# Causal masking and piece layout of the attention row-maximum pass, moved between TensorE and VectorE

A Trainium2 kernel in raw Bass, reviewed for correctness before it was run.

## The reference

~~~python
import numpy as np
import jax
import jax.numpy as jnp
def _softmax(x, axis=-1):
    return jax.nn.softmax(x, axis=axis)
def _gelu(x):
    return jax.nn.gelu(x, approximate=True)
def _silu(x):
    return jax.nn.silu(x)
def _sigmoid(x):
    return jax.nn.sigmoid(x)
def _layernorm(x, axis=-1, eps=1e-05):
    m = jnp.mean(x, axis=axis, keepdims=True)
    v = jnp.var(x, axis=axis, keepdims=True)
    return (x - m) / jnp.sqrt(v + eps)
def _scatter_add(tgt, idx, src, axis=0):
    return tgt.at[idx].add(src)
def _segment_sum(src, seg, n):
    return jax.ops.segment_sum(src, seg, n)
kernel_name = 'mk_seq_postln_d1_jaxref_r8_01cee5'
def setup_inputs(seed: int=0):
    np.random.seed(seed)
    _w = jnp.asarray
    def _L0_attn_setup():
        import jax, jax.numpy as jnp
        import numpy as np
        H, NS = (16, 8)
        key = jax.random.key(seed)
        ks = jax.random.split(key, 8)
        B, S, Dm = (1, 256, 256)
        hd = Dm // H
        return {'hidden_states': jax.random.normal(ks[0], (B, S, Dm), jnp.float32), 'Wq': jax.random.normal(ks[1], (Dm, Dm), jnp.float32) * 0.02, 'Wk': jax.random.normal(ks[2], (Dm, Dm), jnp.float32) * 0.02, 'Wv': jax.random.normal(ks[3], (Dm, Dm), jnp.float32) * 0.02, 'Wo': jax.random.normal(ks[4], (Dm, Dm), jnp.float32) * 0.02, 'splat_positions': jax.random.normal(ks[5], (H, NS, hd), jnp.float32) * 0.02, 'splat_directions': jax.random.normal(ks[6], (H, NS, hd), jnp.float32) * 0.02, 'splat_log_scales': jnp.full((H, NS), np.float32(np.log(0.8)), jnp.float32), 'splat_log_amplitudes': jnp.full((H, NS), np.float32(-np.log(NS)), jnp.float32), 'directional_strength': jnp.float32(0.4), 'position_sensitivity': jnp.float32(0.3), 'gsa_strength': jnp.float32(-4.0)}
    _L0_attn_in = _L0_attn_setup()
    def _L0_ffn_setup():
        import jax, jax.numpy as jnp
        import numpy as np
        def _sparsify_2to4(h):
            B, S, I = h.shape
            g = h.reshape(B, S, I // 4, 4)
            a = jnp.abs(g)
            _, idx = jax.lax.top_k(a, 2)
            pos = jnp.arange(4)
            mask = (pos == idx[..., 0:1]) | (pos == idx[..., 1:2])
            return (g * mask.astype(g.dtype)).reshape(B, S, I)
        key = jax.random.key(seed)
        k1, k2, k3, k4 = jax.random.split(key, 4)
        B, S, H, I = (4, 256, 256, 1024)
        x = jax.random.normal(k1, (B, S, H), dtype=jnp.float32)
        w_gate = jax.random.normal(k2, (H, I), dtype=jnp.float32) / np.sqrt(H)
        w_up = jax.random.normal(k3, (H, I), dtype=jnp.float32) / np.sqrt(H)
        w_down = jax.random.normal(k4, (I, H), dtype=jnp.float32) / np.sqrt(I)
        return {'x': x, 'w_gate': w_gate, 'w_up': w_up, 'w_down': w_down}
    _L0_ffn_in = _L0_ffn_setup()
    _d = {'L0_attn_hidden_states': _L0_attn_in['hidden_states'], 'L0_attn_Wq': _L0_attn_in['Wq'], 'L0_attn_Wk': _L0_attn_in['Wk'], 'L0_attn_Wv': _L0_attn_in['Wv'], 'L0_attn_Wo': _L0_attn_in['Wo'], 'L0_attn_splat_positions': _L0_attn_in['splat_positions'], 'L0_attn_splat_directions': _L0_attn_in['splat_directions'], 'L0_attn_splat_log_scales': _L0_attn_in['splat_log_scales'], 'L0_attn_splat_log_amplitudes': _L0_attn_in['splat_log_amplitudes'], 'L0_attn_directional_strength': _L0_attn_in['directional_strength'], 'L0_attn_position_sensitivity': _L0_attn_in['position_sensitivity'], 'L0_attn_gsa_strength': _L0_attn_in['gsa_strength'], 'L0_ffn_w_gate': _L0_ffn_in['w_gate'], 'L0_ffn_w_up': _L0_ffn_in['w_up'], 'L0_ffn_w_down': _L0_ffn_in['w_down']}
    _x0 = _d['L0_attn_hidden_states']
    _d['L0_attn_hidden_states'] = jax.random.normal(jax.random.fold_in(jax.random.key(seed), 1), (1, 1024, 256), dtype=_x0.dtype)
    del _x0
    return _d
def reference(L0_attn_hidden_states, L0_attn_Wq, L0_attn_Wk, L0_attn_Wv, L0_attn_Wo, L0_attn_splat_positions, L0_attn_splat_directions, L0_attn_splat_log_scales, L0_attn_splat_log_amplitudes, L0_attn_directional_strength, L0_attn_position_sensitivity, L0_attn_gsa_strength, L0_ffn_w_gate, L0_ffn_w_up, L0_ffn_w_down):
    def _L0_attn_ref(hidden_states, Wq, Wk, Wv, Wo, splat_positions, splat_directions, splat_log_scales, splat_log_amplitudes, directional_strength, position_sensitivity, gsa_strength):
        import jax, jax.numpy as jnp
        import numpy as np
        H, NS = (16, 8)
        B, S, Dm = hidden_states.shape
        Hn, Ns, hd = splat_positions.shape
        def heads(x):
            return x.reshape(B, S, Hn, hd).transpose(0, 2, 1, 3)
        q = heads(hidden_states @ Wq.T)
        k = heads(hidden_states @ Wk.T)
        v = heads(hidden_states @ Wv.T)
        scores = jnp.einsum('bhid,bhjd->bhij', q, k) / jnp.sqrt(jnp.float32(hd))
        mask = jnp.tril(jnp.ones((S, S), bool))
        neg = jnp.finfo(scores.dtype).min
        def out_proj(attn):
            o = jnp.einsum('bhij,bhjd->bhid', attn, v)
            return o.transpose(0, 2, 1, 3).reshape(B, S, Dm) @ Wo.T
        std_out = out_proj(jax.nn.softmax(jnp.where(mask, scores, neg), axis=-1))
        scales = jnp.exp(splat_log_scales)
        amps = jnp.exp(splat_log_amplitudes)
        dirn = splat_directions / (jnp.linalg.norm(splat_directions, axis=-1, keepdims=True) + 1e-08)
        def splat_feats(x):
            diff = x[:, :, :, None, :] - splat_positions[None, :, None, :, :]
            gauss = jnp.exp(-0.5 * jnp.sum(diff * diff, -1) / (scales ** 2)[None, :, None, :])
            dirp = jnp.tanh(jnp.einsum('bhsnd,hnd->bhsn', diff, dirn))
            return (gauss, dirp)
        qg, qd = splat_feats(q)
        kg, kd = splat_feats(k)
        amp_b = amps[None, :, None, :]
        splat_attn = jnp.einsum('bhin,bhjn->bhij', amp_b * qg, kg) + directional_strength * jnp.einsum('bhin,bhjn->bhij', amp_b * qg * qd, kg * kd)
        gsa_scores = scores + position_sensitivity * splat_attn
        gsa_out = out_proj(jax.nn.softmax(jnp.where(mask, gsa_scores, neg), axis=-1))
        blend = jnp.minimum(jnp.float32(0.03), jax.nn.sigmoid(gsa_strength) * 0.15)
        return (1.0 - blend) * std_out + blend * gsa_out
    def _L0_ffn_ref(x, w_gate, w_up, w_down):
        import jax, jax.numpy as jnp
        import numpy as np
        def _sparsify_2to4(h):
            B, S, I = h.shape
            g = h.reshape(B, S, I // 4, 4)
            a = jnp.abs(g)
            _, idx = jax.lax.top_k(a, 2)
            pos = jnp.arange(4)
            mask = (pos == idx[..., 0:1]) | (pos == idx[..., 1:2])
            return (g * mask.astype(g.dtype)).reshape(B, S, I)
        h = jax.nn.silu(jnp.einsum('bsh,hi->bsi', x, w_gate)) * jnp.einsum('bsh,hi->bsi', x, w_up)
        h_sparse = _sparsify_2to4(h)
        return jnp.einsum('bsi,ih->bsh', h_sparse, w_down)
    x = L0_attn_hidden_states
    x = _layernorm(x + _L0_attn_ref(x, L0_attn_Wq, L0_attn_Wk, L0_attn_Wv, L0_attn_Wo, L0_attn_splat_positions, L0_attn_splat_directions, L0_attn_splat_log_scales, L0_attn_splat_log_amplitudes, L0_attn_directional_strength, L0_attn_position_sensitivity, L0_attn_gsa_strength), axis=-1)
    x = _layernorm(x + _L0_ffn_ref(x, L0_ffn_w_gate, L0_ffn_w_up, L0_ffn_w_down), axis=-1)
    return x
_drawn_inputs = setup_inputs
def setup_inputs(seed=0):
    import zlib
    import numpy as np
    out = dict(_drawn_inputs(seed))
    spreads = {'L0_attn_splat_log_scales': (-0.2231435477733612, 0.6),
     'L0_attn_splat_log_amplitudes': (-2.079441547393799, 0.6)}
    factors = {'L0_attn_Wq': 8.0,
     'L0_attn_Wk': 8.0,
     'L0_attn_Wv': 3.762,
     'L0_attn_Wo': 3.835,
     'L0_attn_splat_positions': 8.0,
     'L0_attn_splat_directions': 8.0}
    for name, (base, spread) in spreads.items():
        noise = np.random.default_rng([zlib.crc32(name.encode()), seed]).standard_normal(out[name].shape)
        drawn = base * np.exp(spread * noise) if base else spread * noise
        out[name] = jnp.asarray(drawn.astype(out[name].dtype))
    for name, factor in factors.items():
        out[name] = (out[name] * factor).astype(out[name].dtype)
    return out
~~~

## The kernel before

This version passed the check below.

Parts that the change does not touch are left out, as marked.

~~~python
from contextlib import ExitStack
import concourse.bass as bass
from concourse import mybir
F32 = mybir.dt.float32
F32R = mybir.dt.float32r
BF16 = mybir.dt.bfloat16
ALU = mybir.AluOpType
ACT = mybir.ActivationFunctionType
AX = mybir.AxisListType.X
P = 128
BANK = 512
EPS = 1e-5
MASKED = -1e30
def build_kernel(nc, X, WQ, WK, WV, WO, POS, DIR, LSC, LAM, DST, PSE, GSA, WG, WU, WD, OUT):
    _, S, D = X.shape
    H, NS, HD = POS.shape
    I = WG.shape[1]
    T = S // P
    KC = D // P
    PAIRS = H // KC
    HPC = H // KC
    G = S // BANK
    TPG = BANK // P
    SPL = 2 * NS
    assert KC == 2 and SPL == HD and HPC * HD == P and G == 2
    ROWS = 3 * (HD + SPL)
    MROW = ROWS
    SROWS = ROWS + 4
    NB = 3
    NP = 3
    SETS = I // (4 * P)
    HC = I // P
    SCALE = float(HD) ** -0.5
    steps = [(p, g, kt) for p in range(PAIRS) for g in range(G) for kt in range(TPG * (g + 1))]
    SPP = len(steps) // PAIRS
    def q_offset(g, kt):
        return max(0, kt - TPG * g) * P
    HALF = BANK // 2
    def score_parts(g, kt):
        d = q_offset(g, kt)
        if kt < TPG * g:
            cut = [(0, BANK, 0, BANK, None)]
        elif d == 0:
            cut = [(0, HALF, 0, HALF, d), (HALF, HALF, HALF, BANK, None)]
        elif d < HALF:
            cut = [(d, HALF, d, d + HALF, d), (HALF, HALF, d + HALF, BANK, None)]
        else:
            cut = [(HALF, HALF, d, BANK, d)]
        return [(hh, v, *part) for hh in range(KC) for part in cut
                for v in ([(0, 1)] if part[1] <= HALF else [(0,), (1,)])]
    parts = [score_parts(g, kt) for _, g, kt in steps]
    parts_by = [sum(len(x) for x in parts[:s]) for s in range(len(steps) + 1)]
    def row_pieces(i):
        if i == 0:
            return [(0, HALF, P)]
        rest = (i - 1) * P
        wide = rest if rest <= BANK else (BANK if rest % HALF == 0 else rest - HALF)
        return ([((i - 1) * P, HALF, HALF)] + ([(0, max(wide, HALF), wide)] if rest else [])
                + ([(wide, HALF, HALF)] if rest > wide else []))
    PIECES = max(len(row_pieces(i)) for i in range(T))
    def row_items(p):
        return [("max", p, hh, i, c, v, nv) for hh in range(KC) for i in range(T)
                for c, piece in enumerate(row_pieces(i))
                for v, nv in (((0, 2),) if piece[1] <= HALF else ((0, 1), (1, 1)))]
    per_pair = len(row_items(0))
    cost_t = [BANK - min(q_offset(g, kt), BANK // 2) for _, g, kt in steps]
    stream = [it for p in range(PAIRS) for it in row_items(p)]
    cost_m = [nv * row_pieces(i)[c][1] for _, _, _, i, c, _, nv in stream]
    NR = 4
    NSC = 7 - NR
    LEAD = 10
    TURN_LAG = 4
    before = (stream[:per_pair] + [("rows", 0)] + stream[per_pair:per_pair + TURN_LAG] + [("turn_max", 0)]
              + stream[per_pair + TURN_LAG:per_pair + LEAD])
    at_step = [[] for _ in steps]
    sent = per_pair + LEAD
    total_t, total_m = float(sum(cost_t)), float(sum(cost_m))
    m_start, run_t = float(sum(cost_m[:sent])), 0.0
    run_m = m_start
    turn_in = -1
    for s in range(len(steps)):
        run_t += cost_t[s]
        here = at_step[s]
        while sent < len(stream) and run_m - m_start < run_t * total_m / total_t:
            here.append(stream[sent])
            run_m += cost_m[sent]
# ... lines 87 to 90 left out
            elif turn_in > 0:
                turn_in -= 1
                if turn_in == 0:
                    here.append(("turn_max", sent // per_pair - 1))
        if sent == len(stream) and turn_in > 0:
            turn_in = 0
            at_step[s + 1].append(("turn_max", PAIRS - 1))
# ... lines 98 to 100 left out
        if p == PAIRS - 1 and g == 1:
            here += {2: [("at", 0), ("at", 1)], 3: [("wo", 0), ("wo", 1)], 6: [("yt", 0), ("yt", 1)]}.get(kt, [])
        if g == 0 and kt == 3 and p > 0:
            here.append(("turn_out", p - 1, 1))
    assert sent == len(stream) and turn_in <= 0
    after = [("turn_out", PAIRS - 1, 1)]
    vector_items = before + [it for here in at_step for it in here] + after
    ring = [it for it in vector_items if it[0] != "rows"]
    ring_at = {it: r for r, it in enumerate(ring)}
    last_steps = (PAIRS - 1) * SPP
    few = len(ring) - len([it for here in at_step[last_steps:] + [after] for it in here if it[0] != "rows"])
    ring_bank = [r % NR if r < few else r % (NR // 2) for r in range(len(ring))]
    score_bank = [NR + n % NSC if n < parts_by[last_steps] else (NR // 2 + n % (NSC + NR // 2))
                  for n in range(parts_by[-1])]
    def latest(banks, end, bank):
        return max([n + 1 for n in range(end) if banks[n] == bank], default=0)
    with ExitStack() as ctx:
        def sem(name):
            return ctx.enter_context(nc.semaphore(name))
        def sb(name, shape, dt, own=ctx, **kw):
            return own.enter_context(nc.sbuf_tensor(name, shape, dt, **kw))
        ps = ctx.enter_context(nc.psum_tensor("ps", [P, 8, BANK], F32))
        x_sb = sb("x_sb", [P, T, D], F32)
        ident = sb("ident", [P, P], F32)
        ident_bf = sb("ident_bf", [P, P], BF16)
        causal = sb("causal", [P, P], BF16)
        wo_hi = sb("wo_hi", [P, KC, D], F32R)
        wo_lo = sb("wo_lo", [P, KC, D], F32R)
        vx = sb("vx", [P, T, H, 32], F32)
        attn = sb("attn", [P, T, D], F32)
        o_sb = sb("o_sb", [P, 2, BANK], F32)
        mpart = sb("mpart", [P, PIECES, T, KC, 2], F32)
        mdiff = sb("mdiff", [P, 2, KC, T], F32)
        mrow = sb("mrow", [P, 2, 2, KC, T], F32)
        m_t = sb("m_t", [64, 2, P], F32)
        rec = sb("rec", [P, 16], F32)
        rw = sb("rw", [P, 16], F32)
        otmp = sb("otmp", [P, TPG, KC, 2, HD], F32)
        sc = sb("sc", [P, 8], F32)
        blend = sb("blend", [P, 8, 2], F32)
        par = sb("par", [P, 2 * HD + 2], F32)
        spread_rows = sb("spread_rows", [P, KC, HPC, 2, NS], F32)
        spar = sb("spar", [P, KC, 2 * HD + 2], F32)
        spl = spar[:, :, 0:2 * HD].rearrange("p c (j d) -> p c j d", j=2)
# ... lines 145 to 150 left out
        rstd = sb("rstd", [P, T, 3], F32)
        first = ExitStack()
        k_st = [sb("k_st0", [P, KC, S], F32R, first)]
        q_st = [sb("q_st0", [P, KC, S], F32R, first)]
        s_st = [sb("s_st0", [P, KC, S], F32R, first)]
        right = ExitStack()
        base_hi = [sb(f"base_hi{n}", [P, KC, S], F32R, right, side="right") for n in "qk"]
# ... lines 158 to 230 left out
        TURNED = 6
# ... lines 232 to 235 left out
        A_USES = ([("xt", b) for b in range(4)] + [("wt", 0), ("wt", 1)] + projections(0)[:2]
                  + [("wt", 2), ("bt", 0), ("bt", 1)] + projections(0)[2:] + features(0)
                  + projections(1) + features(1) + [("v", b) for b in range(4)] + [("wt", 3)])
        A_READ = {"xt": "ad", "wt": "ad", "bt": "d", "proj": "ad", "gauss": "a", "dirp": "a", "v": "a"}
        def units(first, end):
            return [(k, m // (4 * SETS), m // 4 % SETS, m % 4) for m in range(first, end) for k in ("gate", "up")]
        F_ORDER = ([("turned",)] + units(0, 1) + [("at", 2), ("at", 3)] + units(1, 2) + [("wo", 2), ("wo", 3)]
                   + units(2, 3) + [("normed",)] + units(3, 4) + [("yt", 2), ("yt", 3)] + units(4, 8 * SETS)
                   + [("down", t) for t in range(T)])
        F_USES = [u for u in F_ORDER if u[0] not in ("turned", "normed")]
        LAST_TILES = [slice(0, TPG), slice(TPG, T)]
        F_READ = {"at": "ad", "wo": "d", "yt": "ad", "gate": "a", "up": "d", "down": "d"}
# ... lines 248 to 252 left out
        A_ACT, A_DVE = counted(A_USES, A_READ, "a"), counted(A_USES, A_READ, "d")
        F_ACT, F_DVE = counted(F_USES, F_READ, "a"), counted(F_USES, F_READ, "d")
# ... lines 255 to 266 left out
        def _(sp):
# ... lines 268 to 280 left out
            def maxima(p):
                sp.wait_ge(ring_free, ring_at[("turn_max", p)] + 1)
                b = p % NB
                sp.dma_start(q_st[b][MROW:MROW + 4, :, :].bitcast(F32), m_t[0:64, p % 2, :]).then_inc(m_loaded, 16)
                sp.dma_start(s_st[b][MROW:MROW + 2, :, :].bitcast(F32), m_t[0:32, p % 2, :]).then_inc(m_loaded, 16)
            sp.wait_ge(consts, 9)
            for w, base, feature in ((0, range(0, 6), range(6, 9)), (1, range(9, 12), range(12, 15))):
                sp.wait_ge(a_act, A_ACT[a_index[("proj", w, 1, 1)] + 1])
# ... lines 289 to 297 left out
            for p in range(PAIRS):
# ... lines 299 to 303 left out
                if p + 3 == PAIRS - 1:
                    for b in range(NB):
                        sp.wait_ge(st_loaded[b], 16 * 15 * len(range(b, PAIRS, NB)))
                    sp.dma_start(raw[0][:], WG.rearrange("(k p) i -> p k i", p=P)).then_inc(raw_loaded[0], 16)
                    sp.dma_start(raw[1][:], WU.rearrange("(k p) i -> p k i", p=P)).then_inc(raw_loaded[1], 16)
# ... lines 309 to 315 left out
        def _(pool):
            pool.memset(ident[:], 0.0).then_inc(consts, 1)
            pool.wait_ge(consts, 1)
            pool.affine_select(out=ident[:], in_=ident[:], compare_op=ALU.not_equal, fill=1.0, base=0,
                               pattern=[[-1, P]], channel_multiplier=1).then_inc(consts, 1)
            pool.memset(spread_rows[:], 0.0).then_inc(spread, 1)
            pool.wait_ge(spread, 1)
            for c in range(KC):
                pool.affine_select(out=spread_rows[:, c], in_=spread_rows[:, c], compare_op=ALU.not_equal, fill=1.0,
                                   base=-HPC * NS * c, pattern=[[-NS, HPC], [0, 2], [-1, NS]],
                                   channel_multiplier=1).then_inc(spread, 1)
            pool.memset(half[:], 1.0).then_inc(consts, 1)
            pool.wait_ge(consts, 3)
            pool.affine_select(out=half[:], in_=half[:], compare_op=ALU.is_ge, fill=0.0, base=-NS,
                               pattern=[[-HD, HPC]], channel_multiplier=1).then_inc(consts, 1)
            pool.wait_ge(consts, 4)
            pool.affine_select(out=half[:], in_=half[:], compare_op=ALU.is_ge, fill=0.0, base=HD - 1,
                               pattern=[[HD, HPC]], channel_multiplier=-1).then_inc(consts, 1)
            pool.wait_ge(spread, 4)
            blocks = xs.rearrange("p c j h d -> p (c j) h d")
            pool.affine_select(out=blocks, in_=blocks, compare_op=ALU.is_ge, fill=0.0, base=0,
                               pattern=[[0, 6], [-HD, HPC], [0, HD]], channel_multiplier=1).then_inc(spread, 1)
            pool.wait_ge(spread, 5)
            pool.affine_select(out=blocks, in_=blocks, compare_op=ALU.is_ge, fill=0.0, base=HD - 1,
                               pattern=[[0, 6], [HD, HPC], [0, HD]], channel_multiplier=-1).then_inc(spread, 1)
            pool.memset(causal[:], 0.0).then_inc(consts, 1)
            pool.wait_ge(consts, 6)
            pool.affine_select(out=causal[:], in_=causal[:], compare_op=ALU.is_ge, fill=MASKED, base=0,
                               pattern=[[-1, P]], channel_multiplier=1).then_inc(consts, 1)
            pool.memset(s_st[0][:].bitcast(F32), 0.0).then_inc(consts, 1)
            pool.wait_ge(consts, 8)
            pool.memset(k_st[0][ROWS:SROWS].bitcast(F32), 1.0).then_inc(consts, 1)
            pool.wait_ge(consts, 9)
            pool.memset(vx[:, :, :, HD:32], 1.0).then_inc(consts, 1)
            for n in range(8):
                w, hf, c = n // 4, n // 2 % 2, n % 2
                cols = slice(hf * BANK, hf * BANK + BANK)
                pool.wait_ge(feat_h, n + 1)
                pool.tensor_tensor(feat_lo[w][:, c, cols], gauss[:, c, cols], feat_hi[w][:, c, cols].bitcast(F32),
                                   ALU.subtract).then_inc(feat_l, 1)
            pool.wait_ge(a_pe, len(A_USES))
            pool.wait_ge(a_act, A_ACT[-1])
            pool.wait_ge(a_dve, A_DVE[-1])
            pool.wait_ge(feat_l, 8)
            for b in range(1, NB):
                pool.memset(s_st[b][:].bitcast(F32), 0.0).then_inc(reused, 1)
                pool.wait_ge(reused, 2 * b - 1)
# ... lines 363 to 370 left out
            for m, (n, src, hi, lo) in enumerate(slices()):
                pool.wait_ge(raw_loaded[n], 16)
                pool.tensor_scalar(hi, src, 1.0, 0.0, ALU.mult, ALU.add).then_inc(prep, 1)
                pool.wait_ge(prep, 2 * m + 1)
                pool.tensor_tensor(lo, src, hi.bitcast(F32), ALU.subtract).then_inc(prep, 1)
# ... lines 376 to 384 left out
        def high_half(act, kind, b, bank):
            dst, t = (at_hi, 2 * P * (b % 2)) if kind == "at" else (yt_hi, 2 * P * b)
            return act.activation(dst[:, :, t:t + 2 * P], ps[:, bank, :].rearrange("p (k t) -> p k t", k=KC), ACT.Copy)
        @block.scalar
        def _(act):
# ... lines 390 to 400 left out
            act.activation(spk[:, :, 3:4], spar[:, :, 2 * HD + 1:2 * HD + 2], ACT.Exp)
            act.activation(sc[:, 3:4], sc[:, 2:3], ACT.Exp, scale=-1.0).then_inc(spl_act, 1)
            act.wait_ge(spl_dve, 2)
            act.activation(spk[:, :, 5:6], spk[:, :, 4:5], ACT.Sqrt).then_inc(spl_act, 1)
            n_feat = 0
            for n, use in enumerate(A_USES):
# ... lines 407 to 450 left out
                elif kind == "v":
                    t = 2 * use[1]
                    act.wait_ge(consts, 10)
                    act.activation(vx[:, t:t + 2, :, 0:HD],
                                   ps[:, bank, :].rearrange("p (t h d) -> p t h d", t=2, h=H), ACT.Copy).then_inc(a_act, 1)
# ... lines 456 to 513 left out
        def _(pe):
            def three(out, lhs, rhs, first, last, **kw):
                pe.matmul(out, lhs[0], rhs[0], start=first, stop=False, **kw)
                pe.matmul(out, lhs[0], rhs[1], start=False, stop=False, **kw)
                return pe.matmul(out, lhs[1], rhs[0], start=False, stop=last, **kw)
            pe.wait_ge(consts, 2)
            for _ in range(24):
                pe.transpose(ps[:, 6, 0:P], ident[:], ident[:])
            for n, use in enumerate(A_USES):
# ... lines 523 to 553 left out
                elif kind == "proj":
                    _, w, hf, c = use
                    cols = slice(hf * BANK, hf * BANK + BANK)
                    dims = slice(P * c, P * c + P)
                    pe.wait_ge(a_dve, A_DVE[max(a_index[("wt", w)], a_index[("xt", 2 * hf + 1)]) + 1])
                    for k in range(KC):
                        mm = three(ps[:, bank, :], (w_hi[:, w, k, dims], w_lo[:, w, k, dims]),
                                   (xt_hi[:, k, cols], xt_lo[:, k, cols]), k == 0, k == KC - 1)
                elif kind == "gauss":
# ... lines 563 to 566 left out
                    pe.matmul(ps[:, bank, :], bt[:, c, 0], lin[:, c, cols], start=True, stop=False)
                    mm = pe.matmul(ps[:, bank, :], bt[:, c, 2], sq[:, c, cols], start=False, stop=True)
                elif kind == "dirp":
                    _, w, hf, c = use
                    mm = pe.matmul(ps[:, bank, :], bt[:, c, 1], lin[:, c, hf * BANK:hf * BANK + BANK],
                                   start=True, stop=True)
                elif kind == "v":
                    pe.wait_ge(a_dve, A_DVE[a_index[("wt", 2)] + 1])
# ... lines 575 to 583 left out
            pe.wait_ge(ident_cast, 1)
            pe.wait_ge(consts, 7)
            def turn_tiles(kind, b, bank):
                src = attn if kind == "at" else y
                for k in range(KC):
                    for t in range(2):
                        o = (2 * k + t) * P
                        mm = pe.transpose(ps[:, bank, o:o + P], src[:, 2 * b + t, P * k:P * (k + 1)], ident[:])
                return mm
            def project_out(b, bank):
                for j in range(2):
                    tok = slice(P * (2 * (b % 2) + j), P * (2 * (b % 2) + j + 1))
                    for k in range(KC):
                        mm = three(ps[:, bank, j * D:(j + 1) * D], (at_hi[:, k, tok], at_lo[:, k, tok]),
                                   (wo_hi[:, k, :], wo_lo[:, k, :]), k == 0, k == KC - 1)
                return mm
            def down(t, u, bank, members=range(4)):
                tok = slice(P * (t % TPG), P * (t % TPG + 1))
                for c in members:
                    m = 4 * (u % SETS) + c
                    mm = pe.matmul(ps[:, bank, 0:D], hid[u % 4][:, c, tok], wd[:, m, :], start=(m == 0), stop=(m == HC - 1))
                return mm
            def item(it):
                if it[0] == "rows":
                    return
                r = ring_at[it]
                slot = ring_bank[r]
                if latest(ring_bank, r, slot):
                    pe.wait_ge(ring_free, latest(ring_bank, r, slot))
                if it[0] == "max":
                    _, p, hh, i, c, v0, nv = it
                    b = p % NB
                    if hh == 0 and i == 0 and v0 == 0:
                        pe.wait_ge(st_loaded[b], 16 * 15 * (p // NB + 1))
                    first, n, _ = row_pieces(i)[c]
                    for v in range(v0, v0 + nv):
                        at = (v - v0) * n
                        mm = pe.matmul(ps[:, slot, at:at + n], (s_st[b], q_st[b])[v][0:ROWS, hh, i * P:(i + 1) * P],
                                       k_st[b][0:ROWS, hh, first:first + n], start=(v == v0), stop=True,
                                       skip_group_check=(v > v0))
                    if c == 0:
                        both = ps[:, slot, :].rearrange("p (v n) -> p v n", v=2)
                        at = i * P - first
                        mm = pe.matmul(both[:, :, at:at + P], ident_bf[:], causal[:].unsqueeze(1).broadcast_to([P, 2, P]),
                                       start=False, stop=True, skip_group_check=True)
                elif it[0] == "turn_max":
                    p = it[1]
                    pe.wait_ge(rows_ready, p + 1)
                    mm = pe.transpose(ps[0:64, slot, 0:P], mrow[:].rearrange("p a b h t -> p (a b h t)"), ident[:])
                elif it[0] in ("at", "yt"):
                    if it[0] == "at":
                        pe.wait_ge(attn_done, G * PAIRS - 1)
                    else:
                        pe.wait_ge(y_ready, 2 * it[1] + 2)
                    mm = turn_tiles(it[0], it[1], slot)
                elif it[0] == "wo":
                    pe.wait_ge(ring_free, ring_at[("at", it[1])] + 1)
                    mm = project_out(it[1], slot)
                else:
                    _, p, g = it
                    n = G * p + g
                    pe.wait_ge(o_evac, n + 1)
                    for t in range(TPG):
                        mm = pe.transpose(ps[:, slot, t * P:(t + 1) * P], o_sb[:, n % 2, t * P:(t + 1) * P], ident[:])
                mm.then_inc(ring_full, 1)
            def values(s):
# ... lines 650 to 654 left out
                for t in range(4):
                    mm = pe.matmul(ps[32 * t:32 * t + 32, 7, off:BANK], vx[:, kt, p + HPC * (t // 2), :],
                                   pr[:, s % NP, t, off:BANK], start=(kt == 0), stop=(kt == TPG * (g + 1) - 1),
                                   skip_group_check=True)
                mm.then_inc(pv_done, 1)
            for it in before:
                item(it)
            def scores(s, t):
                p, g, kt = steps[s]
                b, n = p % NB, parts_by[s] + t
                hh, vs, start, width, _, _, diagonal = parts[s][t]
                bank = score_bank[n]
                if s % SPP == 0 and t == 0:
                    pe.wait_ge(m_loaded, 32 * (p + 1))
                if latest(score_bank, n, bank):
                    pe.wait_ge(exp_done, latest(score_bank, n, bank))
                if bank < NR:
                    pe.wait_ge(ring_free, latest(ring_bank, few, bank))
                for j, v in enumerate(vs):
                    q = g * BANK + start
                    mm = pe.matmul(ps[:, bank, j * width:(j + 1) * width], k_st[b][0:SROWS, hh, kt * P:(kt + 1) * P],
                                   (s_st[b], q_st[b])[v][0:SROWS, hh, q:q + width], start=(j == 0), stop=True,
                                   skip_group_check=(j > 0))
                if diagonal is not None:
                    both = ps[:, bank, :].rearrange("p (v q) -> p v q", v=2)
                    at = diagonal - start
                    mm = pe.matmul(both[:, :, at:at + P], causal[:], ident_bf[:].unsqueeze(1).broadcast_to([P, 2, P]),
                                   start=False, stop=True, skip_group_check=True)
                mm.then_inc(s_full, 1)
            for s in range(len(steps)):
                mine = list(at_step[s])
                for t in range(len(parts[s])):
                    scores(s, t)
                    for _ in range(4 // len(parts[s])):
                        if mine:
                            item(mine.pop(0))
                for it in mine:
                    item(it)
                if s >= 1:
                    values(s - 1)
            values(len(steps) - 1)
            pe.wait_ge(exp_done, parts_by[-1])
            pe.wait_ge(ring_free, ring_at[("yt", 1)] + 1)
            pe.wait_ge(prep, 16)
            pe.wait_ge(raw_loaded[2], 16)
            n = -1
            for use in F_ORDER:
# ... lines 702 to 710 left out
                elif bank < NR and n < 8:
                    pe.wait_ge(ring_free, latest(ring_bank, len(ring), bank))
                bank_free(pe, F_USES, F_READ, F_ACT, F_DVE, f_act, f_dve, n)
                if kind in ("at", "yt"):
                    if kind == "at":
                        pe.wait_ge(attn_done, G * PAIRS)
                    else:
                        pe.wait_ge(y_ready, 2 * use[1] + 2)
                    mm = turn_tiles(kind, use[1], bank)
                elif kind == "wo":
                    pe.wait_ge(f_dve, F_DVE[f_index[("at", use[1])] + 1])
                    mm = project_out(use[1], bank)
                elif kind in ("gate", "up"):
                    _, nn, s, c = use
                    cols = slice(nn * BANK, nn * BANK + BANK)
                    if nn == 1:
                        pe.wait_ge(f_dve, F_DVE[f_index[("yt", 3)] + 1])
                    hi, lo = (wg_hi, wg_lo) if kind == "gate" else (wu_hi, wu_lo)
                    for k in range(KC):
                        mm = three(ps[:, bank, :], (hi[:, k, s, c], lo[:, k, s, c]),
# ... lines 731 to 751 left out
        def compare(dve, u):
# ... lines 753 to 756 left out
            dve.tensor_tensor(beats[:, 3:5, :], mag[:, 1:2, :].broadcast_to([P, 2, BANK]), mag[:, 2:4, :], ALU.is_ge)
            dve.tensor_tensor(beats[:, 5, :], mag[:, 2, :], mag[:, 3, :], ALU.is_ge).then_inc(compared, 1)
        def add_beats(dve, u):
            dve.wait_ge(compared, u + 1)
            dve.tensor_tensor(sums[:, 0:2, :], beats[:, 0:4:3, :], beats[:, 1:5:3, :], ALU.add)
            dve.tensor_tensor(sums[:, 2:4, :], beats[:, 1:3, :], beats[:, 3:5, :], ALU.add).then_inc(summed, 1)
        def add_wins(dve, u):
            dve.wait_ge(summed, 2 * u + 1)
# ... lines 765 to 773 left out
        def _(dve):
            links = [0]
            def link(ins, between=None):
                links[0] += 1
                ins.then_inc(chain, 1)
                if between is not None:
                    turned_low(between)
                dve.wait_ge(chain, links[0])
            def turned_low(n):
# ... lines 783 to 790 left out
                dve.tensor_tensor(lo, src, hi.bitcast(F32), ALU.subtract).then_inc(a_dve, 1)
            dve.wait_ge(consts, 2)
            dve.tensor_copy(ident_bf[:], ident[:]).then_inc(ident_cast, 1)
            dve.wait_ge(spl_loaded, 16 * 7)
            dve.wait_ge(by_row, 1)
# ... lines 796 to 800 left out
            dve.tensor_reduce(spk[:, :, 8:9], spsq[:, :, 0, :], AX, ALU.add)
            dve.tensor_reduce(spk[:, :, 4:5], spsq[:, :, 1, :], AX, ALU.add).then_inc(spl_dve, 1)
            link(dve.tensor_scalar(sc[:, 4:5], sc[:, 3:4], 1.0, None, ALU.add))
            link(dve.reciprocal(sc[:, 5:6], sc[:, 4:5]))
            link(dve.tensor_scalar(sc[:, 6:7], sc[:, 5:6], 0.15, 0.03, ALU.mult, ALU.min), 0)
            dve.tensor_copy(blend[:, :, 1:2], sc[:, 6:7].unsqueeze(1).broadcast_to([P, 8, 1]))
            dve.tensor_scalar(blend[:, :, 0:1], sc[:, 6:7].unsqueeze(1).broadcast_to([P, 8, 1]), -1.0, 1.0, ALU.mult, ALU.add)
            dve.wait_ge(consts, 5)
            link(dve.tensor_reduce(spk[:, 0, 9:10], half[:], AX, ALU.add), 1)
            dve.tensor_copy(spk[:, 1, 9:10], spk[:, 0, 9:10])
# ... lines 811 to 825 left out
            for c in range(KC):
                ins = dve.tensor_copy(xs[:, c], spt[:, c].unsqueeze(2).broadcast_to([P, 3, HPC, HD]))
            ins.then_inc(spread, 1)
            for n in range(5, TURNED):
                turned_low(n)
            n_feat = 0
            for n, use in enumerate(A_USES):
# ... lines 833 to 843 left out
                elif kind == "proj":
# ... lines 845 to 849 left out
                    dve.scalar_tensor_tensor(out=base_lo[w][:, c, cols], in0=ps[:, bank, :],
                                             scalar=SCALE if w == 0 else 1.0, in1=base_hi[w][:, c, cols].bitcast(F32),
                                             op0=ALU.mult, op1=ALU.subtract).then_inc(a_dve, 1)
                elif kind == "dirp":
                    _, w, hf, c = use
                    cols = slice(hf * BANK, hf * BANK + BANK)
                    dve.wait_ge(a_act, A_ACT[n + 1])
                    link(dve.tensor_scalar(dirp[:, c, cols], dirp[:, c, cols], spk[:, c, 11 if w == 0 else 9:][:, 0:1],
                                           spk[:, c, 10:11], ALU.mult, ALU.add))
                    if w == 0:
                        dve.scalar_tensor_tensor(out=gauss[:, c, cols], in0=gauss[:, c, cols], scalar=spk[:, c, 12:13],
                                                 in1=dirp[:, c, cols], op0=ALU.mult, op1=ALU.mult).then_inc(feat_f, 1)
                    else:
                        dve.tensor_tensor(gauss[:, c, cols], gauss[:, c, cols], dirp[:, c, cols], ALU.mult).then_inc(feat_f, 1)
            def low_half(kind, b, bank):
                hi, lo = (at_hi, at_lo) if kind == "at" else (yt_hi, yt_lo)
                t = 2 * P * (b % 2 if kind == "at" else b)
                return dve.tensor_tensor(lo[:, :, t:t + 2 * P], ps[:, bank, :].rearrange("p (k t) -> p k t", k=KC),
                                         hi[:, :, t:t + 2 * P].bitcast(F32), ALU.subtract)
            def residual(t, bank):
                return dve.tensor_tensor(y[:, t:t + 2, :], ps[:, bank, :].rearrange("p (t d) -> p t d", t=2),
                                         x_sb[:, t:t + 2, :], ALU.add)
            def variance(tiles, src):
                for t in tiles:
                    ins = dve.bn_stats(stats[:, t, :], src[:, t, :])
                link(ins)
                for t in tiles:
                    ins = dve.bn_aggr(mv[:, t, :], stats[:, t, :])
                link(ins)
            def add_eps(tiles):
                dve.tensor_scalar(rstd[:, tiles, 0:1], mv[:, tiles, 1:2], EPS, None, ALU.add).then_inc(var_ready, 1)
            def normalize(tiles, src, dst, count, done):
                dve.wait_ge(std_ready, count)
                link(dve.reciprocal(rstd[:, tiles, 2:3], rstd[:, tiles, 1:2]))
                for t in range(tiles.start, tiles.stop):
                    dve.tensor_scalar(dst[:, t, :], src[:, t, :], mv[:, t, 0:1], rstd[:, t, 2:3],
                                      ALU.subtract, ALU.mult).then_inc(done, 1)
            r = 0
            for it in vector_items:
                slot = ring_bank[min(r, len(ring) - 1)]
                if it[0] == "rows":
                    dve.wait_ge(ring_free, r)
                    for c in range(1, PIECES):
                        t = min(i for i in range(T) if len(row_pieces(i)) > c)
                        link(dve.tensor_tensor(mpart[:, 0, t:T], mpart[:, 0, t:T], mpart[:, c, t:T], ALU.max))
                    plain = mpart[:, 0, :, :, 0].rearrange("p t h -> p h t")
                    guided = mpart[:, 0, :, :, 1].rearrange("p t h -> p h t")
                    dve.tensor_scalar(mdiff[:, 0], plain, -1.0, None, ALU.mult)
                    link(dve.tensor_tensor(mdiff[:, 1], plain, guided, ALU.subtract))
                    if it[1] >= 1:
                        dve.wait_ge(ring_full, ring_at[("turn_max", it[1] - 1)] + 1)
                    link(dve.tensor_copy(mrow[:, :, 0].bitcast(F32R), mdiff[:]))
                    dve.tensor_tensor(mrow[:, :, 1].bitcast(F32R), mdiff[:], mrow[:, :, 0], ALU.subtract).then_inc(rows_ready, 1)
                    continue
                dve.wait_ge(ring_full, r + 1)
                if it[0] == "max":
                    _, p, hh, i, c, v, nv = it
                    n = row_pieces(i)[c][2]
                    dve.tensor_reduce(mpart[:, c, i, hh, v:v + nv],
                                      ps[:, slot, :].rearrange("p (v n) -> p v n", v=nv)[:, :, 0:n],
                                      AX, ALU.max).then_inc(ring_free, 1)
                elif it[0] == "turn_max":
                    if it[1] >= 2:
                        dve.wait_ge(m_loaded, 32 * (it[1] - 1))
                    dve.tensor_copy(m_t[:, it[1] % 2, :], ps[0:64, slot, 0:P]).then_inc(ring_free, 1)
                elif it[0] in ("at", "yt"):
                    dve.wait_ge(half_hi, it[1] + (1 if it[0] == "at" else 3))
                    low_half(it[0], it[1], slot).then_inc(ring_free, 1)
                elif it[0] == "wo":
                    residual(2 * it[1], slot).then_inc(ring_free, 1)
                    dve.wait_ge(ring_free, r + 1)
                    variance([2 * it[1], 2 * it[1] + 1], y)
                    if it[1] == 1:
                        add_eps(slice(0, TPG))
                        normalize(slice(0, TPG), y, y, 1, y_ready)
                else:
                    _, p, g = it
                    sums_v = ps[:, slot, :].rearrange("p (a e) -> p a e", e=32)
                    link(dve.reciprocal(rec[:].unsqueeze(2), sums_v[:, :, HD:HD + 1]))
                    link(dve.tensor_tensor(rw[:], rec[:], blend[:].rearrange("p a v -> p (a v)"), ALU.mult))
                    dve.tensor_tensor(otmp[:].rearrange("p t h v d -> p (t h v) d"), sums_v[:, :, 0:HD],
                                      rw[:].unsqueeze(2).broadcast_to([P, 16, HD]), ALU.mult).then_inc(ring_free, 1)
                    dve.wait_ge(ring_free, r + 1)
                    dst = attn[:, TPG * g:TPG * (g + 1), :].rearrange("p t (h e) -> p t h e", h=KC)
                    dve.tensor_tensor(dst[:, :, :, HD * p:HD * (p + 1)], otmp[:, :, :, 0, :], otmp[:, :, :, 1, :],
                                      ALU.add).then_inc(attn_done, 1)
                r += 1
            n = -1
            for use in F_ORDER:
# ... lines 939 to 948 left out
                if "a" in F_READ[kind]:
                    dve.wait_ge(f_act, F_ACT[n + 1])
                if kind in ("at", "yt"):
                    low_half(kind, use[1], bank).then_inc(f_dve, 1)
                elif kind == "wo":
# ... lines 954 to 973 left out
                else:
                    t = use[1]
                    dve.tensor_tensor(x_sb[:, t, :], ps[:, bank, 0:D], y[:, t, :], ALU.add).then_inc(f_dve, 1)
                    for m, tiles in enumerate(LAST_TILES):
                        if t == tiles.stop - 1:
# ... lines 979 to 984 left out
_INS = ["L0_attn_hidden_states", "L0_attn_Wq", "L0_attn_Wk", "L0_attn_Wv", "L0_attn_Wo",
# ... lines 986 to 988 left out
def kernel(**inputs):
# ... lines 990 to 995 left out
    for name in _INS:
# ... lines 997 to 1000 left out
        args.append(nc.dram_tensor(f"in_{name}_dram", a.shape, _mybir.dt.from_np(a.dtype), kind="ExternalInput").ap())
    out = nc.dram_tensor("out_0_dram", (1, 1024, 256), _mybir.dt.float32, kind="ExternalOutput").ap()
# ... lines 1003 to 1006 left out
~~~

## The change

The row-maximum pass drops its masking matmuls on TensorE. Each 128-query row block is cut into at most two key pieces, with the diagonal always at the end of the last piece. VectorE adds the causal mask and takes the maximum in one `tensor_tensor_reduce`, reading a right-aligned slice of a 512-wide `causal` band. Earlier pieces, which need no mask, keep the plain `tensor_reduce`.

~~~diff
--- before.py
+++ after.py
@@ -50,19 +50,15 @@
                 for v in ([(0, 1)] if part[1] <= HALF else [(0,), (1,)])]
     parts = [score_parts(g, kt) for _, g, kt in steps]
     parts_by = [sum(len(x) for x in parts[:s]) for s in range(len(steps) + 1)]
     def row_pieces(i):
-        if i == 0:
-            return [(0, HALF, P)]
-        rest = (i - 1) * P
-        wide = rest if rest <= BANK else (BANK if rest % HALF == 0 else rest - HALF)
-        return ([((i - 1) * P, HALF, HALF)] + ([(0, max(wide, HALF), wide)] if rest else [])
-                + ([(wide, HALF, HALF)] if rest > wide else []))
+        n = (i + 1) * P
+        return [(0, n, n)] if n <= BANK else [(0, n - BANK, n - BANK), (n - BANK, BANK, BANK)]
     PIECES = max(len(row_pieces(i)) for i in range(T))
     def row_items(p):
         return [("max", p, hh, i, c, v, nv) for hh in range(KC) for i in range(T)
                 for c, piece in enumerate(row_pieces(i))
-                for v, nv in (((0, 2),) if piece[1] <= HALF else ((0, 1), (1, 1)))]
+                for v, nv in (((0, 2),) if max(piece[1], HALF) <= HALF else ((0, 1), (1, 1)))]
     per_pair = len(row_items(0))
     cost_t = [BANK - min(q_offset(g, kt), BANK // 2) for _, g, kt in steps]
     stream = [it for p in range(PAIRS) for it in row_items(p)]
     cost_m = [nv * row_pieces(i)[c][1] for _, _, _, i, c, _, nv in stream]
@@ -122,9 +118,10 @@
         ps = ctx.enter_context(nc.psum_tensor("ps", [P, 8, BANK], F32))
         x_sb = sb("x_sb", [P, T, D], F32)
         ident = sb("ident", [P, P], F32)
         ident_bf = sb("ident_bf", [P, P], BF16)
-        causal = sb("causal", [P, P], BF16)
+        causal = sb("causal", [P, BANK], BF16)
+        unused = sb("unused", [P, BANK], BF16)
         wo_hi = sb("wo_hi", [P, KC, D], F32R)
         wo_lo = sb("wo_lo", [P, KC, D], F32R)
         vx = sb("vx", [P, T, H, 32], F32)
         attn = sb("attn", [P, T, D], F32)
@@ -339,10 +336,10 @@
             pool.affine_select(out=blocks, in_=blocks, compare_op=ALU.is_ge, fill=0.0, base=HD - 1,
                                pattern=[[0, 6], [HD, HPC], [0, HD]], channel_multiplier=-1).then_inc(spread, 1)
             pool.memset(causal[:], 0.0).then_inc(consts, 1)
             pool.wait_ge(consts, 6)
-            pool.affine_select(out=causal[:], in_=causal[:], compare_op=ALU.is_ge, fill=MASKED, base=0,
-                               pattern=[[-1, P]], channel_multiplier=1).then_inc(consts, 1)
+            pool.affine_select(out=causal[:], in_=causal[:], compare_op=ALU.is_ge, fill=MASKED, base=BANK - P,
+                               pattern=[[-1, BANK]], channel_multiplier=1).then_inc(consts, 1)
             pool.memset(s_st[0][:].bitcast(F32), 0.0).then_inc(consts, 1)
             pool.wait_ge(consts, 8)
             pool.memset(k_st[0][ROWS:SROWS].bitcast(F32), 1.0).then_inc(consts, 1)
             pool.wait_ge(consts, 9)
@@ -615,18 +612,14 @@
                     b = p % NB
                     if hh == 0 and i == 0 and v0 == 0:
                         pe.wait_ge(st_loaded[b], 16 * 15 * (p // NB + 1))
                     first, n, _ = row_pieces(i)[c]
+                    n = max(n, HALF)
                     for v in range(v0, v0 + nv):
                         at = (v - v0) * n
                         mm = pe.matmul(ps[:, slot, at:at + n], (s_st[b], q_st[b])[v][0:ROWS, hh, i * P:(i + 1) * P],
                                        k_st[b][0:ROWS, hh, first:first + n], start=(v == v0), stop=True,
                                        skip_group_check=(v > v0))
-                    if c == 0:
-                        both = ps[:, slot, :].rearrange("p (v n) -> p v n", v=2)
-                        at = i * P - first
-                        mm = pe.matmul(both[:, :, at:at + P], ident_bf[:], causal[:].unsqueeze(1).broadcast_to([P, 2, P]),
-                                       start=False, stop=True, skip_group_check=True)
                 elif it[0] == "turn_max":
                     p = it[1]
                     pe.wait_ge(rows_ready, p + 1)
                     mm = pe.transpose(ps[0:64, slot, 0:P], mrow[:].rearrange("p a b h t -> p (a b h t)"), ident[:])
@@ -677,9 +670,9 @@
                                    skip_group_check=(j > 0))
                 if diagonal is not None:
                     both = ps[:, bank, :].rearrange("p (v q) -> p v q", v=2)
                     at = diagonal - start
-                    mm = pe.matmul(both[:, :, at:at + P], causal[:], ident_bf[:].unsqueeze(1).broadcast_to([P, 2, P]),
+                    mm = pe.matmul(both[:, :, at:at + P], causal[:, BANK - P:BANK], ident_bf[:].unsqueeze(1).broadcast_to([P, 2, P]),
                                    start=False, stop=True, skip_group_check=True)
                 mm.then_inc(s_full, 1)
             for s in range(len(steps)):
                 mine = list(at_step[s])
@@ -883,8 +876,9 @@
                 link(dve.reciprocal(rstd[:, tiles, 2:3], rstd[:, tiles, 1:2]))
                 for t in range(tiles.start, tiles.stop):
                     dve.tensor_scalar(dst[:, t, :], src[:, t, :], mv[:, t, 0:1], rstd[:, t, 2:3],
                                       ALU.subtract, ALU.mult).then_inc(done, 1)
+            dve.wait_ge(consts, 7)
             r = 0
             for it in vector_items:
                 slot = ring_bank[min(r, len(ring) - 1)]
                 if it[0] == "rows":
@@ -904,11 +898,20 @@
                 dve.wait_ge(ring_full, r + 1)
                 if it[0] == "max":
                     _, p, hh, i, c, v, nv = it
                     n = row_pieces(i)[c][2]
-                    dve.tensor_reduce(mpart[:, c, i, hh, v:v + nv],
-                                      ps[:, slot, :].rearrange("p (v n) -> p v n", v=nv)[:, :, 0:n],
-                                      AX, ALU.max).then_inc(ring_free, 1)
+                    if c < len(row_pieces(i)) - 1:
+                        dve.tensor_reduce(mpart[:, c, i, hh, v:v + nv],
+                                          ps[:, slot, :].rearrange("p (v n) -> p v n", v=nv)[:, :, 0:n],
+                                          AX, ALU.max).then_inc(ring_free, 1)
+                    else:
+                        for j in range(nv):
+                            at = j * max(n, HALF)
+                            ins = dve.tensor_tensor_reduce(
+                                out=unused[:, 0:n], in0=ps[:, slot, at:at + n], in1=causal[:, BANK - n:BANK],
+                                scale=1.0, scalar=-3e38, op0=ALU.add, op1=ALU.max,
+                                accum_out=mpart[:, c, i, hh, v + j:v + j + 1])
+                        ins.then_inc(ring_free, 1)
                 elif it[0] == "turn_max":
                     if it[1] >= 2:
                         dve.wait_ge(m_loaded, 32 * (it[1] - 1))
                     dve.tensor_copy(m_t[:, it[1] % 2, :], ps[0:64, slot, 0:P]).then_inc(ring_free, 1)
~~~

## The check

The check is the build for the chip, then a run in the instruction-level simulator with its race detector on. The run must end, and the outputs must be finite and agree with the reference within bounds. The ways it can end:

A. it passes
B. a data race: two accesses to the same memory (SBUF, PSUM or DRAM) that nothing orders, a PSUM bank conflict among them
C. a semaphore race: a wait that different increments can meet, or an increment or clear that is not ordered with a wait and can change what the wait sees
D. deadlock or hang: instructions wait on each other for ever, whether the build finds the cycle, the simulator stops, or the run times out
E. NaN or inf turns up in an output or on the way
F. wrong values: finite, but they differ from the reference by more than the check allows
G. a read of memory that was never written or still holds another tile's data, or an access out of bounds
H. the build refuses the kernel: no space, an operand or instruction that the hardware rules do not allow, or a check of the builder such as low-precision accumulation
I. the chip stops the program with an error

## The review, before the run

**Mask geometry.** `affine_select` with `base=BANK - P` keeps zero where j <= 384 + p. For a last piece of n keys ending at (i+1)·128, column j reads `causal[:, BANK - n + j]`. Both n <= 512 and the 512-wide second piece then reduce to key <= 128·i + p, which is correct. The transposed score path uses `causal[:, BANK - P:BANK]`, where column 384 + j is zero for j <= p. That equals the old 128-wide tile.

**Pieces.** Blocks 0–3 have one piece of 128, 256, 384 or 512 keys. Blocks 4–7 have a first piece of 128, 256, 384 or 512, then 512. `PIECES` falls from 3 to 2. The merge in `rows` starts at t = 4, and blocks 4–7 all own a second piece, so no unwritten `mpart` entry is read. The padded 256-wide matmul stays inside S = 1024. Its extra columns are dropped, since the reads use the true n at offset `j * max(n, HALF)`, matching TensorE's `at = (v - v0) * n`.

**PSUM bits.** The first variant starts with `start=True` and the second writes disjoint columns with `start=False`, as before. The removed mask matmul left no accumulation open.

**Ring counts.** Items per head half are 1+1+2+2+3+3+4+4 = 20, so 40 per pair, the same as before. Each `max` item still increments `ring_free` once, on the last `ins`. With two reductions, the increment follows both reads of the bank. VectorE finishes in order; `variance` already relies on this by linking only the last `bn_stats`.

**Schedule and deadlock.** `cost_m` now sees unpadded widths. One pair costs 18432 and the first ten items cost 4352. At the end of step 12p − 1 the stream has reached item 40(p+1)+10, past the `turn_max` lag of 4. For the last pair the stream ends at step 80 and `turn_max` lands in step 81, before step 84 waits on `m_loaded`. The closing assertion holds.

**New cross-engine read.** VectorE now reads `causal`, written by GpSimd. `dve.wait_ge(consts, 7)` covers the seventh increment, the band's `affine_select`; TensorE already used the same wait. GpSimd needs VectorE's `spread` increment before that point, and VectorE issues it earlier, so there is no cycle.

**Least trusted place: `out=unused[:, 0:n]`.** Every masked reduction writes the same scratch, and two run back to back when `nv` is 2. Nothing waits between them. This is a write after a write on one engine, and nobody reads the tile. The Trainium skill's "VectorE: DVE Perf Modes" warns about same-engine read-after-write; this is not one. "PSUM — Partial Sum Buffer" calls the VectorE queue strict FIFO, so the order of these writes is fixed. TensorE's warm-up already writes bank 6 twenty-four times without waits. A detector that demands a semaphore even here would report a race.

**`mpart` visibility.** The `accum_out` columns are read in `rows` after `dve.wait_ge(ring_free, r)`, which covers every earlier item. The overwrite for the next pair comes after linked reads.

**Operand rules.** There is one PSUM input and one SBUF input, all from partition 0. The BF16 output is in SBUF and the accumulator is an F32 [P,1] column. The remaining build doubts are a builder rule on this instruction and space. `causal` and `unused` add 1792 bytes per partition, and `mpart` returns 128. The left-out allocations hide the margin.

**Numerics.** −1e30 plus a score stays finite in BF16 and F32, and −3e38 is a finite seed. Each row has its diagonal key, so the maximum is never a masked value. Softmax is invariant to its shift, so small rounding of the maximum cancels.

Chances: A 64%, B 16%, C 2%, D 2%, E 1%, F 3%, G 1%, H 10%, I 1%.

Forecast: A

## The result

The version failed with a data race.

~~~text
RaceCondition: Single-core race (core 0)
WRITE(unused) without proper synchronization with prior op WRITE(unused) which is DVE instruction #71, but this WRITE is only synchronized with DVE instructions through #70.
Prior Instruction I-4515 : DVE TENSOR_TENSOR_REDUCE_ADD_MAX wait:S[ring_full]>=1 out=[dt.bfloat16@unused_set:[[512, 128], [1, 128]], dt.float32@mpart_set:[[64, 128], [1, 1]]] in=[dt.float32@ps_set:[[4096, 128], [1, 128]], dt.bfloat16@causal_set+384:[[512, 128], [1, 128]], -300000000000000000000000000000000000000, 1] isa_opcode=174 verify=True op_name=TENSOR_TENSOR_REDUCE_ADD_MAX rd1_en=True subdim=0 shape=CustomDveShape.TTSS imm2=0.0 row=1 perf_max=0 stateful=False 
Current Instruction I-4516 : DVE TENSOR_TENSOR_REDUCE_ADD_MAX out=[dt.bfloat16@unused_set:[[512, 128], [1, 128]], dt.float32@mpart_set+1:[[64, 128], [1, 1]]] in=[dt.float32@ps_set+256:[[4096, 128], [1, 128]], dt.bfloat16@causal_set+384:[[512, 128], [1, 128]], -300000000000000000000000000000000000000, 1] isa_opcode=174 verify=True op_name=TENSOR_TENSOR_REDUCE_ADD_MAX rd1_en=True subdim=0 shape=CustomDveShape.TTSS imm2=0.0 row=1 perf_max=0 stateful=False 
~~~

## The repair

A later version passed the same check. Against the failing version:

~~~diff
--- before.py
+++ after.py
@@ -114,19 +114,18 @@
         def sem(name):
             return ctx.enter_context(nc.semaphore(name))
         def sb(name, shape, dt, own=ctx, **kw):
             return own.enter_context(nc.sbuf_tensor(name, shape, dt, **kw))
         ps = ctx.enter_context(nc.psum_tensor("ps", [P, 8, BANK], F32))
         x_sb = sb("x_sb", [P, T, D], F32)
         ident = sb("ident", [P, P], F32)
         ident_bf = sb("ident_bf", [P, P], BF16)
         causal = sb("causal", [P, BANK], BF16)
-        unused = sb("unused", [P, BANK], BF16)
         wo_hi = sb("wo_hi", [P, KC, D], F32R)
         wo_lo = sb("wo_lo", [P, KC, D], F32R)
         vx = sb("vx", [P, T, H, 32], F32)
         attn = sb("attn", [P, T, D], F32)
         o_sb = sb("o_sb", [P, 2, BANK], F32)
         mpart = sb("mpart", [P, PIECES, T, KC, 2], F32)
         mdiff = sb("mdiff", [P, 2, KC, T], F32)
         mrow = sb("mrow", [P, 2, 2, KC, T], F32)
         m_t = sb("m_t", [64, 2, P], F32)
@@ -901,19 +900,19 @@
                     n = row_pieces(i)[c][2]
                     if c < len(row_pieces(i)) - 1:
                         dve.tensor_reduce(mpart[:, c, i, hh, v:v + nv],
                                           ps[:, slot, :].rearrange("p (v n) -> p v n", v=nv)[:, :, 0:n],
                                           AX, ALU.max).then_inc(ring_free, 1)
                     else:
                         for j in range(nv):
                             at = j * max(n, HALF)
                             ins = dve.tensor_tensor_reduce(
-                                out=unused[:, 0:n], in0=ps[:, slot, at:at + n], in1=causal[:, BANK - n:BANK],
+                                out=ps[:, slot, at:at + n], in0=ps[:, slot, at:at + n], in1=causal[:, BANK - n:BANK],
                                 scale=1.0, scalar=-3e38, op0=ALU.add, op1=ALU.max,
                                 accum_out=mpart[:, c, i, hh, v + j:v + j + 1])
                         ins.then_inc(ring_free, 1)
                 elif it[0] == "turn_max":
                     if it[1] >= 2:
                         dve.wait_ge(m_loaded, 32 * (it[1] - 1))
                     dve.tensor_copy(m_t[:, it[1] % 2, :], ps[0:64, slot, 0:P]).then_inc(ring_free, 1)
                 elif it[0] in ("at", "yt"):
                     dve.wait_ge(half_hi, it[1] + (1 if it[0] == "at" else 3))
~~~

## Which parts matter

Each of these was run through the same check:

- only the part of the repair at lines 910 to 910 (from `out=unused[:, 0:n], in0=ps[:, slot, at:at + n], in1=causal[:, BANK - n`) of the failing version: failed with a data race ("RaceCondition: Single-core race (core 0) / WRITE(pr) without proper synchronization with prior op READ(feat_lok) that updates st_loaded2 to 224, but this WRITE only waited on st_loaded2 >= 0. The prior op is SDMA packets on HWDGE queue of SP (qSPDynamicHW) engines 0,1,2,3,4,5,6,7,8,9,10,11,12,13,14,15 (#45 on engine 0). / Prior Instruction I-107 :  SP DMACopy out=[dt.float32@k_st2_set+131072:[[2048, 16], [1, 2048]]] in=[dt.float32@feat_lok_set+65536:[[2048, 16], [1, 2048]]] queue=qSPDynamicHW mode=Copy oob_is_err=True cce_op=AluOpType.bypass single_packe")

## Why

**The fault.** The change adds one scratch tile, `unused = sb("unused", [P, BANK], BF16)`. Every masked reduction writes it through `out=unused[:, 0:n]`. Where `nv` is 2, the loop `for j in range(nv)` issues two such instructions in a row. Only the last carries `ins.then_inc(ring_free, 1)`, and no wait stands between them.

**How the message comes about.** The prior instruction waits for `S[ring_full]>=1`. The code waits for `r + 1`, so r is 0, the first ring item: pair 0, `hh` 0, block 0, `nv` 2. There n is 128, so `in1` is `causal[:, 384:512]`, and `at` is 0 and then 256. The tool shows `causal_set+384`, `ps_set` then `ps_set+256`, and `mpart_set` then `mpart_set+1`. The PSUM input and the accumulator column move with j, but both outputs are `unused[:, 0:128]`. The first instruction, DVE #71, increments nothing, and neither a wait nor an explicit drain stands between the two, so the second is not ordered after it. The tool says it is synchronized only through #70.

**A wait inside the pair would not be enough.** The next ring item, block 1, writes `unused[:, 0:256]` after waiting for `ring_full` 2. TensorE fills bank 1 for it without any `ring_free` wait, because `latest` returns 0 for a bank not yet used. Through this handshake a later item gains order with the items up to the one that last used its own bank, four back while `NR` banks rotate, but not with the three between. One shared scratch is therefore unordered across neighbouring items too.

**The repair.** `out=ps[:, slot, at:at + n]` sends the discarded sums back over the columns the instruction has just read. The two j outputs are disjoint: 0:128 and 256:384 for n = 128, or 0:256 and 256:512 for n = 256. A bank's next writer is TensorE, which waits on `ring_free`, and in the ring loop VectorE returns to it after a new `ring_full`. That cures the first race, because the masked reductions no longer write shared bytes without order. The output also becomes F32 in PSUM.

**The deleted allocation matters as well.** With only the `out=` line changed and `unused` still allocated, the check fails with a different race: `WRITE(pr)` against `READ(feat_lok)`, a DMA into `k_st2`. That DMA raises `st_loaded2` to 224, and the write waits only for 0. A full load counts 16 * 15 = 240, so 224 is the fourteenth of the fifteen.

The `WRITE(pr)` and the `READ(feat_lok)` here are of two differently named SBUF tensors, and such a write and read conflict only if they share bytes. `unused` takes 512 × 2 = 1024 bytes per partition, and removing it makes the whole repair pass. The likeliest reading is that this scratch displaced later tensors so that `pr` landed on `feat_lok`. The failing version has the same allocations, so it presumably held this second race behind the first. On that reading, deleting the allocation removes the overlap; it adds no wait to the `pr` writer.

Both repair lines are needed. The deletion alone would leave an undefined name (not run). The wider `causal`, the new pieces and `dve.wait_ge(consts, 7)` stay in the passing version and are not at fault for the reported race.

**Not settled.** The addresses of `pr` and `feat_lok`, the instruction that writes `pr`, and the lines that release and reuse SBUF are not printed. Whether `unused` could stay if it were allocated elsewhere, with a cure for its own race, was not run.

## On a chip

The reported race on `unused` should do no harm to the result: the code never reads that tile, so it does not matter which write lands last. The race behind it, `pr` written while a DMA may still read `feat_lok`, could put wrong rows into `k_st2` on a chip if the write came first. This rests on the code and the tool messages; no chip run is shown.

## The review in hindsight

The review reached the exact line and named the cause, then chose another letter. It wrote "Nothing waits between them" and "A detector that demands a semaphore even here would report a race", yet gave B 16% and forecast A.

The step that went wrong is the one from the strict FIFO queue to "so the order of these writes is fixed": issue order was taken as order for the race detector. The support offered, "TensorE's warm-up already writes bank 6 twenty-four times without waits", concerns another engine and was carried over to VectorE unchecked.

The printed VectorE code pointed the other way. It uses `link(...)` on its `rec` and `rw` steps, and after writing `otmp` it executes `dve.wait_ge(ring_free, r + 1)` before reading it. The author makes same-engine dependences explicit with semaphores, and the printed lines give no VectorE precedent for two unwaited writes of the same bytes. The review also limited the doubt to back-to-back writes; `latest` shows neighbouring ring items are unordered too.

The 1792 extra bytes were weighed only as a question of space. The lines that would show whether `pr` moves onto `feat_lok` are left out, so that part could not be checked.

## What to carry to other kernels

When a VectorE instruction must produce an output nobody needs, treat that output as a real buffer: list its writers and find the semaphore wait or explicit drain between each two. This check does not accept queue order on VectorE as that wait, even when nothing reads the bytes. If the output goes to a destination already guarded by a handshake, such as the bank just read, check that the handshake orders every writer and reader of those bytes. In a kernel that reuses SBUF by hand, a new allocation can also put other tensors on top of each other, so recheck the waits of tensors that move.
